# A change to a kernel

A Trainium2 kernel in raw Bass. Each change is traced through the code before it is run; then its result is given, and at the end why.

## The inputs

The reference program's inputs, by name, type and shape:

~~~text
x: float32 [4, 512, 128]
ctx_1024: float32 [4, 32, 128]
L0_xattn_wq: float32 [128, 128]
L0_xattn_bq: float32 [128]
L0_xattn_wk: float32 [128, 128]
L0_xattn_bk: float32 [128]
L0_xattn_wv: float32 [128, 128]
L0_xattn_bv: float32 [128]
L0_xattn_wo: float32 [128, 128]
L0_xattn_bo: float32 [128]
L0_ffn_Wr: float32 [128, 8]
L0_ffn_br: float32 [8]
L0_ffn_W_up: float32 [4, 128, 341]
L0_ffn_b_up: float32 [4, 341]
L0_ffn_W_down: float32 [8, 341, 128]
L0_ffn_b_down: float32 [8, 128]
L1_xattn_Wq: float32 [128, 128]
L1_xattn_Wkv: float32 [256, 128]
L1_xattn_Wout: float32 [128, 128]
L1_ffn_W1: float32 [8, 512, 128]
L1_ffn_b1: float32 [8, 512]
L1_ffn_W2: float32 [8, 128, 512]
L1_ffn_b2: float32 [8, 128]
~~~

## The kernel

This version passes the check below. Parts that the changes do not touch are left out, as marked.

~~~python
from contextlib import ExitStack
import numpy as np
import concourse.bass as bass
from concourse import mybir
B, SEQ, D = 4, 512, 128
KV = 32
P = 128
N_TOK = B * SEQ
TILES = N_TOK // P
TPB = SEQ // P
HEADS = (16, 8)
EXPERTS, GROUPS = 8, 4
CAP = N_TOK // EXPERTS
HALVES = CAP // P
F = int(D * 4 * (2.0 / 3.0))
FT = (F + P - 1) // P
BIAS_ROW = 96
F_LAST = BIAS_ROW
GEMMS, INTER = 8, 512
OT = INTER // P
TPG = TILES // GEMMS
BITS = 3
STEPS = 10
# ... lines 24 to 26 left out
ROW = D + EXPERTS
SLOT_B = 16
# ... lines 29 to 42 stand in the diff
I16, I32, U32 = mybir.dt.int16, mybir.dt.int32, mybir.dt.uint32
ALU = mybir.AluOpType
# ... lines 45 to 58 left out
class Chain:
    def __init__(self, engine, semaphore):
        self.engine, self.semaphore, self.count = engine, semaphore, 0
    def step(self, instruction):
        instruction.then_inc(self.semaphore, 1)
        self.count += 1
    def settle(self):
        self.engine.wait_ge(self.semaphore, self.count)
def build(nc, ins, out):
    with ExitStack() as ctx:
        def sb(name, shape, dt=F32):
            return ctx.enter_context(nc.sbuf_tensor(name, shape, dt))
        def sem(name):
            return ctx.enter_context(nc.semaphore(name))
        bank = [ctx.enter_context(nc.psum_tensor(f"bank{i}", [P, 512], F32)) for i in range(8)]
        TX = bank[0]
        ring = bank[1:4]
        score_bank = bank[4:6]
        ctx_bank, sum_bank = bank[6], bank[7]
        q1_bank = ctx_bank, sum_bank
        last_ctx, last_sum = ring[0], ring[1]
# ... lines 80 to 86 stand in the diff
        csm = sb("csm", [P, CSM_W], F16)
        ident_bf = sb("ident_bf", [P, P], BF16)
        c16 = sb("c16", [P, C16_W], F16)
        kbits = sb("kbits", [P, STEPS * 8], I32)
        csum = sb("csum", [P, CSUM_W])
        def k32(name):
            return c32[:, C32[name][0]:C32[name][1]]
# ... lines 94 to 107 left out
        w_up = sb("w_up", [P, GROUPS, FT, P])
        b_up = sb("b_up", [P, GROUPS, FT])
        w_down = sb("w_down", [P, EXPERTS, FT, D])
        w1 = sb("w1", [P, GEMMS, OT, D])
        w2t = sb("w2t", [P, GEMMS, OT, D])
        b1c = sb("b1c", [P, OT, 32])
        b2b = sb("b2b", [P, GEMMS, D])
        w21 = sb("w21", [P, GEMMS, D])
        c21 = sb("c21", [P, GEMMS, D])
        x_in = sb("x_in", [P, TILES, D])
        x_mid = sb("x_mid", [P, TILES, D])
        x_add = sb("x_add", [P, TILES, D])
        xn = sb("xn", [P, TILES, D])
# ... lines 121 to 132 left out
        k_bdr = sb("k_bdr", [P, B, 512], F32R)
        v_bd = sb("v_bd", [P, B, D])
        q_ab = sb("q_ab", [P, 2, SEQ])
        q_a, q_b = q_ab[:, 0, :], q_ab[:, 1, :]
        c_one = q_ab[:, :, :].rearrange("p a (g d) -> p (a g) d", d=D)
        q_t = [sb(f"q_t{i}", [P, SEQ]) for i in range(2)]
        q_tr = [sb(f"q_tr{i}", [P, SEQ], F32R) for i in range(2)]
        m_max = sb("m_max", [P, TPB, 16])
        m_hl = [sb(f"m_hl{i}", [P, TPB, 32], BF16) for i in range(2)]
        m_t = [sb(f"m_t{i}", [P, SEQ], BF16) for i in range(2)]
        probs_all = sb("probs", [P, 4, SEQ])
        probs = [probs_all[:, i, :] for i in range(4)]
# ... lines 145 to 151 left out
        weight = sb("weight", [P, TILES, EXPERTS])
# ... lines 153 to 156 left out
        pos_a = sb("pos_a", [P, TILES, EXPERTS])
# ... lines 158 to 172 left out
        slot_token = sb("slot_token", [P, HALVES * EXPERTS], I32)
        rows = (probs_all[:, :, :].rearrange("p a n -> p (a n)")[:, 0:SPARSE * HALVES * ROW]
# ... lines 175 to 181 stand in the diff
            home = (x_add, mid_one)[f]
# ... lines 183 to 189 stand in the diff
        load = {n: sem(f"load_{n}") for n in (
            "x0", "x1", "x2", "x3", "c32", "c32_first", "csm", "late", "kbits", "w_att0", "att1", "b_row",
# ... lines 192 to 196 left out
        log_ready, rough_ready, sum_pool = sem("log_ready"), sem("rough_ready"), sem("sum_pool")
# ... lines 198 to 200 left out
        xn_t_ready = [sem(f"xn_t_ready{n}") for n in range(4)]
# ... lines 202 to 237 left out
        att = [Attention(0), Attention(1)]
# ... lines 239 to 245 left out
        ids_place_psum, ids_slots_ready = sem("ids_place_psum"), sem("ids_slots_ready")
        dispatched = [sem(f"dispatched{i}") for i in range(2)]
        y_init = sem("y_init")
        gathered = [sem(f"gathered{i}") for i in range(SPARSE)]
        dense_up_psum, dense_mid, mid_ones = sem("dense_up_psum"), sem("dense_mid"), sem("mid_ones")
        dense_psum, dense_added = sem("dense_psum"), sem("dense_added")
        rows_psum, rows_t_ready = sem("rows_psum"), sem("rows_t_ready")
# ... lines 253 to 263 stand in the diff
            sem("fin_psum"), sem("fin_copied"), sem("fin_pool"), sem("fin_ready"))
# ... lines 265 to 268 left out
        def tok(ap):
            return ap.rearrange("(p t) d -> p t d", t=TILES)
# ... lines 271 to 283 left out
        def _(sp):
# ... lines 285 to 310 left out
            sp.wait_ge(zeroed, 1)
            for i in range(Y_BUFFERS):
                sp.dma_start(tok(y[i]), zero[:, None, :].to_broadcast([P, TILES, D])).then_inc(y_init, 16)
            for b in range(B):
                span = slice(TPB * b, TPB * (b + 1))
                wait_tokens_late(sp, 1, b)
# ... lines 317 to 332 stand in the diff
                else:
                    sp.wait_ge(fin_ready, TPB * (b - 1))
                sp.dma_start(out[:, TPB * b:TPB * (b + 1), :], xn[:, TPB * b:TPB * (b + 1), :]).then_inc(stored, 16)
            sp.wait_ge(stored, 16 * B)
        def pe_transpose_context(pe, L):
            pe.wait_ge(load["ctx"], 16)
            pe.wait_ge(load["c32_first"], 16)
            nc.tensor.transpose(score_bank[0][:, 0:P], ctx_rows[:, :], k32("ident")).then_inc(L.ctx_psum, 1)
        def pe_project_keys(pe, L):
            W = w_att[L.a]
            pe.wait_ge(load["w_att0" if L.a == 0 else "att1"], 16 * (1 + L.a))
            pe.wait_ge(att[0].ctx_t_ready, 1)
# ... lines 345 to 352 left out
                    last = nc.tensor.matmul(L.v_bank[:, b * P:(b + 1) * P], k32("ones"), k32("bv"),
                                            start=False, stop=True)
# ... lines 355 to 403 left out
        def pe_project_q(pe, L, n, b):
            pe.wait_ge(xn_t_ready[n], b + 1)
            for i in range(2):
                q_product(L, b, i, pe_fill(pe, L, use_q(L, b) + i)).then_inc(L.ring_filled, 1)
        def q_product(L, b, i, dst):
            rhs = xn_t[:, TPB * b:TPB * (b + 1), :].rearrange("p j t -> p (j t)")
# ... lines 410 to 415 stand in the diff
            per = 512 // width
            dst = pe_fill(pe, L, use_max(L, b) + i)
# ... lines 418 to 423 left out
        def pe_transpose_maxima(pe, L, n, b):
            rows_m = 2 * L.heads
            if b == B - 1:
                pe.wait_ge(xn_t_ready[n + 1], 1)
# ... lines 428 to 448 left out
        def pe_spread(pe, L, b):
            dst = last_sum if b == B - 1 else sum_bank
# ... lines 451 to 461 left out
        def pe_values(pe, L, b):
# ... lines 463 to 465 left out
            for summing in (False, True):
                if summing:
                    dst = last_sum if last_batch else sum_bank
                    if 1 <= b < B - 1:
                        pe.wait_ge(L.resid_done, b)
                else:
                    dst = last_ctx if last_batch else ctx_bank
                    if 1 <= b < B - 1:
                        pe.wait_ge(L.att_ready, b)
                if summing:
                    pe.wait_ge(load["csum"], 16)
# ... lines 477 to 495 left out
            last.then_inc(L.out_psum, 1)
# ... lines 497 to 503 stand in the diff
                else:
                    pe.wait_ge(L.k_bd_pool, b + 1 if L.a == 0 else b + 2)
            pe_transpose_tokens(pe, n, 0, TX)
# ... lines 507 to 509 left out
            if L.a == 0:
# ... lines 511 to 517 stand in the diff
            for g in range(2):
# ... lines 519 to 521 left out
            pe.wait_ge(load["csm"], 16)
            pe.wait_ge(ident_ready, 1)
            pe.wait_ge(L.v_bd_ready, 1)
            for b in range(B):
                pe_transpose_maxima(pe, L, n, b)
                if b == 0:
# ... lines 528 to 532 left out
                        pe_scores(pe, L, 0, g)
# ... lines 534 to 540 stand in the diff
                        pe_max_scores(pe, L, 1, g)
# ... lines 542 to 573 left out
            if aside is not None:
                aside()
            pe_project_out(pe, L, B - 1)
        def act_tokens(act, n, b, src):
# ... lines 578 to 584 stand in the diff
                act.wait_ge(L.q_ready, b + 1)
                nc.scalar.activation(q_tr[b % 2][:, :], q_t[b % 2][:, :], ACT.Copy).then_inc(L.qr_ready, 1)
# ... lines 587 to 589 left out
            if L.a == 0:
# ... lines 591 to 598 stand in the diff
                act.wait_ge(L.m_psum, b + 1)
                nc.scalar.activation(m_t[b % 2][0:rows_m, :], TX[:, :].bitcast(BF16)[0:rows_m, 0:SEQ],
                                     ACT.Copy).then_inc(L.m_t_ready, 1)
# ... lines 602 to 627 left out
        def dve_attention(dve, chain, L, n, resid, early):
            cos, sin = rope[L.a][:, 0, :], rope[L.a][:, 1, :]
            def query(b):
# ... lines 631 to 633 left out
                for i, (dst, table) in enumerate(((q_a, cos), (q_b, sin))):
                    if b == 1:
                        src, filled, read, count = q1_bank[i], L.q1_psum, L.q1_read, i + 1
                    else:
                        src, filled, read, count = ring[(u + i) % 3], L.ring_filled, L.ring_read, u + i + 1
# ... lines 639 to 668 left out
            def residual(b):
# ... lines 670 to 672 left out
                span = slice(TPB * b, TPB * (b + 1))
# ... lines 674 to 710 left out
        def act_rough(act, n, b):
            span = slice(TPB * b, TPB * (b + 1))
# ... lines 713 to 716 left out
        def dve_refine(dve, chain, n, b, batches=1):
            span = slice(TPB * b, TPB * (b + batches))
# ... lines 719 to 731 left out
        def pool_refine(pool, chain, n, b):
            ops = nc.gpsimd
            span = slice(TPB * b, TPB * (b + 1))
# ... lines 735 to 749 left out
        def pool_normalise(pool, chain, x, n, b):
# ... lines 751 to 753 left out
            span = slice(TPB * b, TPB * (b + 1))
# ... lines 755 to 759 left out
        def _(pool):
            chain = Chain(pool, pool_step)
            P_ = nc.gpsimd
# ... lines 763 to 778 left out
            pool.wait_ge(load["c32_first"], 16)
            pool.wait_ge(att[0].k_rot_ready, 1)
            four_heads(P_, att[0]).then_inc(att[0].k_bd_pool, 1)
            for b in range(1, B):
                if b > 1:
                    pool_normalise(pool, chain, x_in, 0, b)
                spread_keys(P_, att[0], b).then_inc(att[0].k_bd_pool, 1)
            pool.wait_ge(load["b_row"], 16)
            for b in range(B):
                P_.tensor_tensor(x_add[:, TPB * b:TPB * (b + 1), :], x_in[:, TPB * b:TPB * (b + 1), :],
                                 b_row[:, None, :].to_broadcast([P, TPB, D]), ALU.add).then_inc(bo_added, 1)
            for b in range(B - 1):
                pool_normalise(pool, chain, x_mid, 1, b)
            pool.wait_ge(att[0].scores_ready, B * att[0].hg)
            pool.wait_ge(xn_dve[1], TPB)
            keys(att[1])
            pool.wait_ge(att[0].out_psum, B)
            pool.wait_ge(att[1].k_bd_pool, 1 + B)
            for b in range(B):
                if b >= 1:
                    pool.wait_ge(mid_ones, b)
# ... lines 800 to 808 stand in the diff
                        rows[:, h * SPARSE + e, :], None, dispatch,
                        bass.IndirectOffsetOnAxis(ap=slot_token[:, c:c + 1].bitcast(U32), axis=0)).then_inc(gathered[e], 16)
            def add(e):
                pool.wait_ge(expert_ready, HALVES * (e + 1))
                earlier = Y_OF[:e].count(Y_OF[e])
                first = earlier == 0
                if first:
                    pool.wait_ge(y_init, 16 * Y_BUFFERS)
                else:
                    pool.wait_ge(added[Y_OF[e]], 16 * HALVES * earlier)
                for h in range(HALVES):
                    c = h * EXPERTS + e
                    P_.indirect_dma_start(
                        y[Y_OF[e]],
                        bass.IndirectOffsetOnAxis(ap=slot_token[:, c:c + 1].bitcast(U32), axis=0),
# ... lines 824 to 841 stand in the diff
                P_.tensor_tensor(x_add[:, TPB * b:TPB * (b + 1), :].rearrange("p (g t) d -> p g t d", t=TPG),
                                 x_mid[:, TPB * b:TPB * (b + 1), :].rearrange("p (g t) d -> p g t d", t=TPG),
                                 c21[:, 2 * b:2 * b + 2, :][:, :, None, :].to_broadcast([P, 2, TPG, D]),
                                 ALU.add).then_inc(x3c_ready, 1)
            def final(b):
                span = slice(TPB * b, TPB * (b + 1))
# ... lines 848 to 854 stand in the diff
            pool.wait_ge(moments_ready[3], B - 1)
            pool.wait_ge(xn_psum[2], B - 1)
            pool_centre(x_mid, slice(TPB * (B - 2), TPB * (B - 1))).then_inc(xn_pool[3], 1)
# ... lines 858 to 863 left out
        def _(act):
            def get(dst, src, name):
                act.dma_start(dst, src).then_inc(load[name], 16)
# ... lines 867 to 877 left out
            act.wait_ge(att[0].ctx_psum, 1)
            nc.scalar.activation(
                ctx_t[:, :, :, :],
                score_bank[0][:, 0:P].rearrange("p (b k) -> p b k", b=B)[:, :, None, :].to_broadcast([P, B, 4, KV]),
                ACT.Copy).then_inc(att[0].ctx_t_ready, 1)
            act_tokens(act, 0, 0, TX)
            act_rough(act, 0, 1)
            nc.scalar.activation(ident_bf[:, :], k32("ident"), ACT.Copy).then_inc(ident_ready, 1)
            act_attention(act, att[0], 0)
# ... lines 887 to 892 stand in the diff
            act.wait_ge(logit_ready, 1)
            nc.scalar.activation(l_exp[:, :, :], logit[:, :, :], ACT.Exp).then_inc(l_exp_ready, 1)
            load_table(ACT.Silu)
            act.wait_ge(att[0].out_psum, B)
            for u in range(DENSE_UPS):
                b, f = u // FT, u % FT
# ... lines 899 to 905 stand in the diff
            act.wait_ge(numbered, 1)
            act.wait_ge(onehot_ready, 1)
            for t in range(TILES // 2):
                nc.scalar.activation(onehot_b[:, t, :, :], onehot_b[:, t, :, :], ACT.Copy,
                                     scale=token_number[:, t:t + 1]).then_inc(numbered, 1)
            def copy_rows(e):
# ... lines 912 to 914 left out
                nc.scalar.activation(rows_t[e % 2][:, :], bank[e % 2][:, 0:CAP], ACT.Copy).then_inc(rows_t_ready, 1)
            copy_rows(0)
            for e in range(SPARSE):
# ... lines 918 to 920 left out
                if e >= 2:
                    act.wait_ge(down_psum, e - 1)
                pair = bank[2 + 2 * (e % 2)], bank[3 + 2 * (e % 2)]
                for f in range(FT):
                    n = P if f < FT - 1 else F_LAST
                    nc.scalar.activation(hidden[e % 2][0:n, f, :], pair[f // 2][0:n, (f % 2) * CAP:(f % 2 + 1) * CAP],
                                         ACT.Silu, bias=b_up[0:n, e // 2, f:f + 1]).then_inc(hidden_ready, 1)
            nc.scalar.preload_act_table_set(LN_EXP)
            act.wait_ge(c_psum, 2)
            for g in range(GEMMS):
# ... lines 931 to 940 stand in the diff
                                     ACT.Copy).then_inc(fin_copied, 1)
            for b, src in ((B - 2, TX), (B - 1, score_bank[1])):
# ... lines 943 to 946 left out
        def _(dve):
            chain = Chain(dve, dve_step)
            V = nc.vector
            dve.wait_ge(load["x0"], 16)
# ... lines 951 to 954 left out
            dve.wait_ge(load["x1"], 16)
            dve_moments(chain, 0, x_in, 1)
            dve_rotate_keys(dve, chain, att[0])
            def early0(step):
# ... lines 959 to 962 left out
                else:
                    dve.wait_ge(load[f"x{step}"], 16)
# ... lines 965 to 978 left out
            chain.step(V.reciprocal(l_sum[:, :], l_sum[:, :]))
            chain.settle()
            V.tensor_tensor(weight[:, :, :], l_exp[:, :, :], l_sum[:, :, None].to_broadcast([P, TILES, EXPERTS]),
                            ALU.mult).then_inc(weight_ready, 1)
# ... lines 983 to 994 stand in the diff
                tried, found, tokens, bits_type, value_type = ((cand_hi, hit_hi, weight_hi, I16, BF16) if upper else
                                                               (cand_w, hit_w, weight, I32, F32))
                after = hit_hi if s + 1 < UPPER_STEPS else hit_w
                base = found[s % 2][:, :, 0:1]
# ... lines 999 to 1025 left out
            V.tensor_tensor(picks[:, 0, 0:TILES, :], weight[:, :, :], limit, ALU.is_gt).then_inc(picks_ready, 1)
            V.tensor_tensor(picks[:, 1, 0:TILES, :], weight[:, :, :], limit, ALU.is_equal).then_inc(picks_ready, 1)
# ... lines 1028 to 1037 left out
            chain.step(V.tensor_tensor(pos_a[:, :, :], pos_k[:, 0, :, :], pos_k[:, 1, :, :], ALU.min))
            chain.settle()
            chain.step(V.tensor_scalar(pos_h[:, 0, :, :], pos_a[:, :, :], ROUND, ROUND, ALU.add, ALU.subtract))
# ... lines 1041 to 1048 stand in the diff
            token = k16("token").rearrange("p (t a e) -> p t a e", t=TILES, a=16)
            def onehot(dst, i, half):
                return V.tensor_tensor(dst[:, half, :, :],
# ... lines 1052 to 1058 left out
            V.tensor_tensor(onehot_b[:, second, :, :], onehot_b[:, second, :, :], token[:, second, :, :],
                            ALU.mult).then_inc(onehot_ready, 1)
            onehot(onehot_a, 0, second).then_inc(onehot_ready, 1)
            dve.wait_ge(ids_place_psum, 1)
# ... lines 1063 to 1092 stand in the diff
            dve_refine(dve, chain, 2, 0)
            for t in range(TPB):
                dve_normalise(x_in, 2, t)
# ... lines 1096 to 1099 left out
            def early2(step):
                if step in (1, 3):
                    b = 2 + step // 2
                    dve.wait_ge(sum_pool, b - 1)
# ... lines 1104 to 1110 left out
            for b in (B - 2, B - 1):
                dve.wait_ge(x3c_ready, b + 1)
                dve.wait_ge(fin_psum, b + 1)
                for j in range(TPB):
# ... lines 1115 to 1118 left out
                    V.scalar_tensor_tensor(xn[:, t, :], src[:, j * D:(j + 1) * D], rstd[:, t:t + 1],
                                           x_add[:, t, :], ALU.mult, ALU.add).then_inc(fin_ready, 1)
        @block.tensor
        def _(pe):
            def raise_clock(n):
                for _ in range(n):
                    nc.tensor.matmul(TX[:, 0:P], zero[:, :], zero[:, :], start=True, stop=True)
            pe.wait_ge(zeroed, 1)
            raise_clock(WARM0[0])
            pe_transpose_context(pe, att[0])
            raise_clock(WARM0[1])
# ... lines 1130 to 1162 stand in the diff
                    last = nc.tensor.matmul(bank[5][:, t * EXPERTS:(t + 1) * EXPERTS], xn_t[:, t, :], wr[:, 0:EXPERTS],
                                            start=False, stop=True, skip_group_check=True)
                return last
            pe.wait_ge(load["router"], 32)
            nc.tensor.matmul(bank[5][:, 0:TILES * EXPERTS], k32("ones"), br[:, :], start=True, stop=True,
                             skip_group_check=True)
# ... lines 1169 to 1177 left out
            def bias_rows(half):
                for k in range(OT):
                    for q in range(4):
                        g = 4 * half + q
                        last = nc.tensor.matmul(bank[4][32 * q:32 * q + 32, half * D:(half + 1) * D], b1c[:, k, :],
                                                w2t[:, g, k, :], start=(k == 0), stop=(k == OT - 1),
                                                skip_group_check=True)
# ... lines 1185 to 1191 stand in the diff
                for t in range(TILES):
                    for i, part in enumerate(counted_parts(s)):
                        if t == part.start:
                            pe.wait_ge(above_ready, 2 * s + 1 + i)
                    last = nc.tensor.matmul(bank[2][:, 0:CANDS * EXPERTS], ksm("ones"), above[:, :, t, :],
# ... lines 1197 to 1202 stand in the diff
            for t in range(TILES):
                last = nc.tensor.matmul(pre[:, :, t + 1:TILES + 1, :], ksm("ones"),
                                        picks[:, :, t:t + 1, :].to_broadcast([P, 2, TILES - t, EXPERTS]),
# ... lines 1206 to 1213 stand in the diff
                    pe.wait_ge(numbered, 1 + TILES // 2)
                last = nc.tensor.matmul(bank[6][:, 0:P], onehot_b[:, t, :, :], onehot_a[:, t, :, :],
                                        start=(t == 0), stop=(t == TILES - 1))
            last.then_inc(ids_place_psum, 1)
            pe.wait_ge(ids_slots_ready, 1)
            by_a = ids[:, :].rearrange("p (h l e) -> p l h e", h=HALVES, l=8)
            for l in range(8):
                last = nc.tensor.matmul(bank[7][:, 0:HALVES * EXPERTS].rearrange("p (h e) -> p h e", h=HALVES),
                                        k16("place")[:, l * P:(l + 1) * P], by_a[:, l, :, :],
# ... lines 1223 to 1229 stand in the diff
                    pe.wait_ge(dense_added, TPB * (3 + e))
                for h in range(HALVES):
                    last = nc.tensor.transpose(bank[e % 2][:, h * P:(h + 1) * P], rows[:, h * SPARSE + e, 0:D],
                                               k32("ident"))
                last.then_inc(rows_psum, 1)
            def up(e):
                pe.wait_ge(rows_t_ready, e + 1)
                if e >= 2:
                    pe.wait_ge(hidden_ready, FT * (e - 1))
                else:
                    pe.wait_ge(dense_added, TPB * (1 + e))
# ... lines 1241 to 1245 left out
            def down(e):
                if e >= 2:
                    pe.wait_ge(expert_ready, HALVES * (e - 1))
                pe.wait_ge(hidden_ready, FT * (e + 1))
# ... lines 1250 to 1253 left out
                last.then_inc(down_psum, 1)
# ... lines 1255 to 1257 left out
            for e in range(SPARSE):
                if e + 1 < SPARSE:
# ... lines 1260 to 1280 stand in the diff
                    pe.wait_ge(att[1].att_ready, B - 1)
                for j in range(TPB):
                    t = TPB * b + j
                    dst = last_sum if b == B - 1 and j >= TPB // 2 else fin_bank[b]
                    last = nc.tensor.matmul(dst[:, j * D:(j + 1) * D], xn_t[:, t, :], w21[:, t // TPG, :],
# ... lines 1286 to 1292 stand in the diff
            pe_transpose_tokens(pe, 3, B - 1, score_bank[1])
            combined_ffn(B - 1)
# ... lines 1295 to 1301 left out
        which, sign = e // 2, np.where(e % 2, 1.0, -1.0)
    else:
        freq = (f4(1.0) / np.power(f4(10000.0), np.arange(0, hd, 2, dtype=f4) / f4(hd))).astype(f4)
        which, sign = e % dim, np.where(e < dim, -1.0, 1.0)
# ... lines 1306 to 1353 left out
def kernel(**inputs):
# ... lines 1355 to 1366 left out
    w_up = np.pad(g["L0_ffn_W_up"], ((0, 0), (0, 0), (0, pad_f))).reshape(GROUPS, D, FT, P).transpose(1, 0, 2, 3)
    b_up = np.pad(g["L0_ffn_b_up"], ((0, 0), (0, pad_f))).reshape(GROUPS, FT, P).transpose(2, 0, 1)
    w_down = np.pad(g["L0_ffn_W_down"], ((0, 0), (0, pad_f), (0, 0))).reshape(EXPERTS, FT, P, D).transpose(2, 0, 1, 3).copy()
# ... lines 1370 to 1399 left out
~~~

## The check

Each version is built for the chip and then run in the instruction-level simulator with its race detector on. The run must end, and the outputs must be finite and agree with the reference within bounds. A version can fail by a data race, a semaphore race, a deadlock, NaN or inf, wrong values, a read of memory that it has not written, or a refusal by the build. The simulator fills memory that was never written with NaN and refuses most reads of bytes that still belong to an earlier tile.

## Change 1, to the kernel above

~~~diff
--- before.py
+++ after.py
@@ -29,14 +29,15 @@
 BELOW = (SLOT_B - 1) / 2
 ROUND = 1.5 * 2.0 ** 27
 EPS = 1e-5
-WARM0, WARM2 = (6, 4), 10
-KEEP_RAMP = 8, 8
+WARM0 = 6, 4
+KEEP_RAMP = 8
 Y_BUFFERS = 4
-DENSE = EXPERTS - 1
-SPARSE = EXPERTS - 1
-Y_OF = (0, 1, 2, 0, 1, 2, 3)
+SPARSE = EXPERTS - 2
+DENSE_GROUP = SPARSE // 2
+Y_OF = (0, 1, 0, 1, 2, 3)
 DENSE_UPS = B * FT
-DENSE_EARLY = 6
+WHILE_LN = 3
+DENSE_EARLY = 10
 LN_EXP = "natural_log_exp_and_others"
 F32, F32R = mybir.dt.float32, mybir.dt.float32r
 BF16, F16 = mybir.dt.bfloat16, mybir.dt.float16
@@ -80,7 +81,7 @@
         w21_bank = TX, ring[2]
         fin_bank = ring[2], ctx_bank, score_bank[0], ring[0]
         dense_ring = bank[0], bank[1], bank[6], bank[7]
-        dense_bank = bank[3], bank[4], bank[0], bank[1]
+        dense_bank = (bank[3], bank[4], bank[0], bank[1]), (bank[7], bank[2], bank[0], bank[1])
         dispatch = nc.dram_tensor("dispatch_rows", [N_TOK, ROW], F32).ap()
         y = [nc.dram_tensor(f"y{i}", [N_TOK, D], F32).ap() for i in range(Y_BUFFERS)]
         c32 = sb("c32", [P, C32_W])
@@ -175,7 +176,7 @@
                 .rearrange("p (c r) -> p c r", r=ROW))
         mid_last = (q_t[0], q_t[1], att_t[0], att_t[1])
         mid_one = sb("mid_one", [P, TILES, P])
-        dense_gate = sb("dense_gate", [P, TILES])
+        dense_gate = sb("dense_gate", [P, TILES, EXPERTS - SPARSE])
         def mid(b, f):
             if f == FT - 1:
                 return mid_last[b][:, :]
@@ -183,7 +184,12 @@
             return home[:, TPB * b:TPB * (b + 1), :].rearrange("p j t -> p (j t)")
         rows_t = [sb(f"rows_t{i}", [P, CAP]) for i in range(2)]
         hidden = [sb(f"hidden{i}", [P, FT, CAP]) for i in range(2)]
-        y_back = xn[:, :, :], mid_one[:, :, :], w1[:, :, :, :].rearrange("p g k d -> p (g k) d")[:, 0:TILES, :], x_add[:, :, :]
+        y_back = (xn[:, :, :], probs_all[:, :, :].rearrange("p a n -> p (a n)").rearrange("p (t d) -> p t d", d=D),
+                  w_down[:, 0:SPARSE, :, :].rearrange("p e f d -> p (e f) d")[:, 0:TILES, :])
+        def y_last(b):
+            if b == B - 1:
+                return x_add[:, TPB * b:TPB * (b + 1), :]
+            return w_up[:, :, :, :].rearrange("p g f d -> p (g f) d")[:, TPB * b:TPB * (b + 1), :]
         expert_out = xn_t[:, :, :].rearrange("p (e h) d -> p e h d", h=HALVES)
         zero = sb("zero", [P, D])
         table_probe = sb("table_probe", [P, 8])
@@ -253,11 +259,12 @@
         up_psum, hidden_ready = sem("up_psum"), sem("hidden_ready")
         down_psum, expert_ready = sem("down_psum"), sem("expert_ready")
         added = [sem(f"added{i}") for i in range(Y_BUFFERS)]
-        y_early = [sem(f"y_early{i}") for i in range(Y_BUFFERS - 1)]
+        y_early = [sem(f"y_early{i}") for i in range(Y_BUFFERS - 2)]
+        y_half = [sem(f"y_half{i}") for i in range(2)]
         y_loaded = [sem(f"y_loaded{b}") for b in range(B)]
         x2_ready = sem("x2_ready")
-        c_psum, c_one_ready, cb_psum, c21_ready = (
-            sem("c_psum"), sem("c_one_ready"), sem("cb_psum"), sem("c21_ready"))
+        c_psum, c_one_ready, cb_psum, c21_copied = (
+            sem("c_psum"), sem("c_one_ready"), sem("cb_psum"), sem("c21_copied"))
         w21_psum, w21_ready = sem("w21_psum"), sem("w21_ready")
         x3c_ready = sem("x3c_ready")
         fin_psum, fin_copied, fin_pool, fin_ready = (
@@ -317,16 +324,23 @@
                 sp.dma_start(tok(dispatch)[:, span, 0:D], xn[:, span, :]).then_inc(dispatched[0], 16)
             sp.wait_ge(weight_ready, 1)
             sp.dma_start(tok(dispatch)[:, :, D:ROW], weight[:, :, :]).then_inc(dispatched[1], 16)
-            for i in range(Y_BUFFERS - 1):
-                if i == 2:
-                    sp.wait_ge(w21_ready, GEMMS)
+            def wait_added(i):
                 sp.wait_ge(added[i], 16 * HALVES * Y_OF.count(i))
-                sp.dma_start(y_back[i], tok(y[i])).then_inc(y_early[i], 16)
-            i = Y_BUFFERS - 1
-            sp.wait_ge(added[i], 16 * HALVES * Y_OF.count(i))
+            wait_added(0)
+            sp.dma_start(y_back[0], tok(y[0])).then_inc(y_early[0], 16)
+            sp.wait_ge(expert_ready, HALVES * SPARSE)
+            wait_added(1)
+            sp.dma_start(y_back[1], tok(y[1])).then_inc(y_early[1], 16)
+            sp.wait_ge(down_psum, SPARSE)
+            wait_added(2)
+            for i in range(2):
+                span = slice(TILES // 2 * i, TILES // 2 * (i + 1))
+                sp.dma_start(y_back[2][:, span, :], tok(y[2])[:, span, :]).then_inc(y_half[i], 16)
+            sp.wait_ge(dense_psum, 2 * B)
+            wait_added(3)
             for b in range(B):
                 span = slice(TPB * b, TPB * (b + 1))
-                sp.dma_start(y_back[i][:, span, :], tok(y[i])[:, span, :]).then_inc(y_loaded[b], 16)
+                sp.dma_start(y_last(b), tok(y[3])[:, span, :]).then_inc(y_loaded[b], 16)
             for b in range(B):
                 if b < 2:
                     sp.wait_ge(fin_pool, b + 1)
@@ -410,6 +424,8 @@
             return nc.tensor.matmul(dst[:, :], w_att[L.a][:, (W_Q, W_QS)[i], :], rhs, start=True, stop=True)
         def pe_project_q1(pe, L, n, i):
             pe.wait_ge(xn_t_ready[n], 2)
+            if L.a == 1 and i == 0:
+                pe.wait_ge(c21_copied, 2)
             q_product(L, 1, i, q1_bank[i]).then_inc(L.q1_psum, 1)
         def pe_max_scores(pe, L, b, i):
             width = L.heads * KV
@@ -497,7 +513,7 @@
         def keep_clock(n, dst):
             for _ in range(n):
                 nc.tensor.matmul(dst[:, :], ksm("ones"), ksm("neg0"), start=True, stop=True)
-        def pe_attention(pe, L, n, aside):
+        def pe_attention(pe, L, n, aside, ramp=None):
             def keys_ready(b):
                 if L.a == 0 and b == 0:
                     pe.wait_ge(L.k_bd_dve, 1)
@@ -511,7 +527,7 @@
                 pe_project_values(pe, L)
             if L.a == 1:
                 pe_transpose_tokens(pe, n, 1, sum_bank)
-                keep_clock(KEEP_RAMP[0], TX)
+                ramp()
             keys_ready(0)
             for i in range(L.hg):
                 pe_max_scores(pe, L, 0, i)
@@ -534,7 +550,7 @@
                     for g in range(2, L.hg):
                         pe_subtract_maxima(pe, L, 0, g)
                     if L.a == 1:
-                        keep_clock(KEEP_RAMP[1], TX)
+                        keep_clock(KEEP_RAMP, TX)
                     pe_transpose_tokens(pe, n, 2, TX)
                     keys_ready(1)
                     for g in range(L.hg):
@@ -578,7 +594,7 @@
             act.wait_ge(xn_psum[n], b + 1)
             nc.scalar.activation(xn_t[:, TPB * b:TPB * (b + 1), :].rearrange("p j t -> p (j t)"), src[:, :],
                                  ACT.Copy).then_inc(xn_t_ready[n], 1)
-        def act_attention(act, L, n):
+        def act_attention(act, L, n, ramp=None):
             def tokens(b):
                 act_tokens(act, n, b, sum_bank if b == 1 else TX)
             def rounded_q(b):
@@ -591,8 +607,11 @@
                 rounded_q(0)
                 tokens(1)
             else:
+                ramp(0)
                 tokens(1)
+                ramp(1)
                 rounded_q(0)
+                ramp(2)
                 act_rough(act, n, 2)
             for b in range(B):
                 rows_m = 2 * L.heads
@@ -800,9 +819,9 @@
                 P_.memset(mid(b, FT - 1)[BIAS_ROW:P, :], 1.0).then_inc(mid_ones, 1)
             def gather(e):
                 if e == 0:
-                    pool.wait_ge(ids_slots_ready, 2)
                     pool.wait_ge(dispatched[0], 16 * B)
                     pool.wait_ge(dispatched[1], 16)
+                    pool.wait_ge(ids_slots_ready, 2)
                 for h in range(HALVES):
                     c = h * EXPERTS + e
                     P_.indirect_dma_start(
@@ -824,18 +843,18 @@
                         expert_out[:, e, h, :], None,
                         compute_op=ALU.bypass if first else ALU.add).then_inc(added[Y_OF[e]], 16)
             pool.wait_ge(mid_ones, B)
-            AHEAD = 6
-            for e in range(AHEAD):
+            for e in range(SPARSE):
                 gather(e)
             for e in range(SPARSE):
                 add(e)
-                if e + AHEAD < SPARSE:
-                    gather(e + AHEAD)
             pool.wait_ge(xn_dve[2], TPB)
             for b in range(2, B):
                 span = slice(TPB * b, TPB * (b + 1))
+                pool.wait_ge(y_half[1], 16)
+                chain.step(P_.tensor_tensor(x_in[:, span, :], x_in[:, span, :], y_back[2][:, span, :], ALU.add))
+                chain.settle()
                 pool.wait_ge(y_loaded[b], 16)
-                P_.tensor_tensor(x_in[:, span, :], x_in[:, span, :], x_add[:, span, :], ALU.add).then_inc(sum_pool, 1)
+                P_.tensor_tensor(x_in[:, span, :], x_in[:, span, :], y_last(b), ALU.add).then_inc(sum_pool, 1)
             for b in range(2, B):
                 pool_normalise(pool, chain, x_in, 2, b)
             def add_bias(b):
@@ -848,7 +867,11 @@
                 pool.wait_ge(fin_copied, b + 1)
                 pool.wait_ge(x3c_ready, b + 1)
                 P_.tensor_tensor(xn[:, span, :], xn[:, span, :], x_add[:, span, :], ALU.add).then_inc(fin_pool, 1)
-            pool.wait_ge(c21_ready, 2)
+            pool.wait_ge(c21_copied, 2)
+            for half in range(2):
+                chain.step(P_.tensor_tensor(c21[:, 4 * half:4 * half + 4, :], c21[:, 4 * half:4 * half + 4, :],
+                                            b2b[:, 4 * half:4 * half + 4, :], ALU.add))
+            chain.settle()
             for b in range(2):
                 pool_normalise(pool, chain, x_mid, 3, b)
                 add_bias(b)
@@ -887,6 +910,8 @@
             def combined(g):
                 act.wait_ge(w21_psum, g + 1)
                 nc.scalar.activation(w21[:, g, :], w21_bank[g % 2][:, 0:D], ACT.Copy).then_inc(w21_ready, 1)
+            for g in range(WHILE_LN):
+                combined(g)
             act_rough(act, 1, B - 1)
             act_tokens(act, 1, B - 2, ring[1])
             act_tokens(act, 1, B - 1, ring[0])
@@ -899,7 +924,7 @@
                 n = P if f < FT - 1 else F_LAST
                 act.wait_ge(dense_up_psum, u + 1)
                 nc.scalar.activation(mid(b, f)[0:n, :], dense_ring[u % 4][0:n, :], ACT.Silu,
-                                     bias=b_up[0:n, DENSE // 2, f:f + 1]).then_inc(dense_mid, 1)
+                                     bias=b_up[0:n, DENSE_GROUP, f:f + 1]).then_inc(dense_mid, 1)
             act.wait_ge(load["late"], 32)
             nc.scalar.activation(token_number[:, :], k16("token").rearrange("p (t n) -> p t n", t=TILES)[:, :, 0],
                                  ACT.Copy).then_inc(numbered, 1)
@@ -931,10 +956,19 @@
                 half = g // 4
                 nc.scalar.activation(c_one[:, g, :], bank[4][:, half * D:(half + 1) * D], ACT.Copy,
                                      scale=k32("crow")[:, g:g + 1]).then_inc(c_one_ready, 1)
-            for g in range(GEMMS):
-                combined(g)
+            combined(WHILE_LN)
             act_rough(act, 2, 0)
-            act_attention(act, att[1], 2)
+            def ramp(step):
+                if step == 0:
+                    act.wait_ge(w21_psum, GEMMS)
+                    nc.scalar.activation(w21[:, WHILE_LN + 1:GEMMS, :].rearrange("p g d -> p (g d)"), bank[5][:, :],
+                                         ACT.Copy).then_inc(w21_ready, 1)
+                else:
+                    half = step - 1
+                    act.wait_ge(cb_psum, half + 1)
+                    nc.scalar.activation(c21[:, 4 * half:4 * half + 4, :].rearrange("p g d -> p (g d)"),
+                                         (ring[2], ctx_bank)[half][:, :], ACT.Copy).then_inc(c21_copied, 1)
+            act_attention(act, att[1], 2, ramp)
             for b in range(2):
                 act.wait_ge(fin_psum, b + 1)
                 nc.scalar.activation(xn[:, TPB * b:TPB * (b + 1), :].rearrange("p j d -> p (j d)"), fin_bank[b][:, :],
@@ -983,12 +1017,6 @@
             dve.wait_ge(weight_ready, 1)
             dve.wait_ge(load["kbits"], 16)
             chain.step(V.tensor_copy(weight_hi[:, :, :], weight[:, :, :].bitcast(BF16)[:, :, 1:2 * EXPERTS:2]))
-            def bias_sum(half):
-                dve.wait_ge(load["late"], 32)
-                dve.wait_ge(cb_psum, half + 1)
-                V.tensor_tensor(c21[:, 4 * half:4 * half + 4, :].rearrange("p g d -> p (g d)"), bank[5 - 3 * half][:, :],
-                                b2b[:, 4 * half:4 * half + 4, :].rearrange("p g d -> p (g d)"),
-                                ALU.add).then_inc(c21_ready, 1)
             between = {1: lambda: dve_values(dve, att[1])}
             for s in range(STEPS):
                 upper = s < UPPER_STEPS
@@ -1041,8 +1069,8 @@
             chain.settle()
             chain.step(V.tensor_tensor(pos_h[:, 1, :, :], pos_a[:, :, :], pos_h[:, 0, :, :], ALU.subtract))
             chain.settle()
-            chain.step(V.scalar_tensor_tensor(dense_gate[:, :], pos_a[:, :, DENSE], float(CAP) - BELOW - 0.5,
-                                              weight[:, :, DENSE], ALU.is_lt, ALU.mult))
+            chain.step(V.scalar_tensor_tensor(dense_gate[:, :, :], pos_a[:, :, SPARSE:], float(CAP) - BELOW - 0.5,
+                                              weight[:, :, SPARSE:], ALU.is_lt, ALU.mult))
             dve.wait_ge(load["late"], 32)
             digits = [k16(name).rearrange("p (a e) -> p a e", e=EXPERTS)[:, None, :, :].to_broadcast([P, TILES // 2, 16, EXPERTS])
                       for name in ("iota_a", "iota_b")]
@@ -1063,30 +1091,44 @@
             V.tensor_tensor(ids[:, :], bank[6][:, 0:P], k32("expert"), ALU.mult).then_inc(ids_slots_ready, 1)
             dve.wait_ge(ids_place_psum, 2)
             V.tensor_copy(slot_token[:, :], bank[7][:, 0:HALVES * EXPERTS]).then_inc(ids_slots_ready, 1)
-            chain.settle()
-            for t in range(TILES):
-                b, j = t // TPB, t % TPB
-                if j == 0:
-                    dve.wait_ge(dense_psum, b + 1)
-                V.scalar_tensor_tensor(x_in[:, t, :], dense_bank[b][:, j * D:(j + 1) * D], dense_gate[:, t:t + 1],
-                                       x_mid[:, t, :], ALU.mult, ALU.add).then_inc(dense_added, 1)
-            for e in range(SPARSE):
+            def dense_sum(i, b, base):
+                dve.wait_ge(dense_psum, B * i + b + 1)
+                for j in range(TPB):
+                    t = TPB * b + j
+                    V.scalar_tensor_tensor(x_in[:, t, :], dense_bank[i][b][:, j * D:(j + 1) * D], dense_gate[:, t, i:i + 1],
+                                           base[:, t, :], ALU.mult, ALU.add).then_inc(dense_added, 1)
+            def scale_rows(e):
                 dve.wait_ge(down_psum, e + 1)
                 for h in range(HALVES):
                     V.tensor_scalar(expert_out[:, e, h, :], bank[6 + e % 2][:, h * D:(h + 1) * D],
                                     rows[:, h * SPARSE + e, D + e:D + e + 1], None, ALU.mult).then_inc(expert_ready, 1)
-            for half in range(2):
-                bias_sum(half)
+            def add_back(i):
+                dve.wait_ge(y_early[i], 16)
+                chain.step(V.tensor_tensor(x_in[:, :, :], x_in[:, :, :], y_back[i], ALU.add))
+                chain.settle()
+            chain.settle()
+            for b in range(B):
+                dense_sum(0, b, x_mid)
             dve.wait_ge(dense_added, TILES)
-            for i in range(Y_BUFFERS - 1):
-                dve.wait_ge(y_early[i], 16)
-                chain.settle()
-                chain.step(V.tensor_tensor(x_in[:, :, :], x_in[:, :, :], y_back[i], ALU.add))
+            dense_sum(1, 0, x_in)
+            for e in range(SPARSE - 1):
+                scale_rows(e)
+            dense_sum(1, 1, x_in)
+            scale_rows(SPARSE - 1)
+            dense_sum(1, 2, x_in)
+            dve.wait_ge(dense_added, TILES + 3 * TPB)
+            add_back(0)
+            dense_sum(1, 3, x_in)
+            dve.wait_ge(dense_added, 2 * TILES)
+            add_back(1)
+            dve.wait_ge(y_half[0], 16)
+            chain.step(V.tensor_tensor(x_in[:, 0:TILES // 2, :], x_in[:, 0:TILES // 2, :], y_back[2][:, 0:TILES // 2, :],
+                                       ALU.add))
             chain.settle()
             def sum_up(b):
                 span = slice(TPB * b, TPB * (b + 1))
                 dve.wait_ge(y_loaded[b], 16)
-                V.tensor_tensor(x_in[:, span, :], x_in[:, span, :], x_add[:, span, :], ALU.add).then_inc(x2_ready, 1)
+                V.tensor_tensor(x_in[:, span, :], x_in[:, span, :], y_last(b), ALU.add).then_inc(x2_ready, 1)
                 dve.wait_ge(x2_ready, b + 1)
                 dve_moments(chain, 2, x_in, b)
             sum_up(0)
@@ -1130,33 +1172,42 @@
             def combined(g):
                 if g == 0:
                     pe.wait_ge(load["ffn1"], 48)
-                if g >= 2:
+                    pe.wait_ge(xn_t_ready[1], 2)
+                if 2 <= g <= WHILE_LN:
                     pe.wait_ge(w21_ready, g - 1)
+                if g <= WHILE_LN:
+                    dst = w21_bank[g % 2][:, 0:D]
+                else:
+                    dst = bank[5][:, (g - WHILE_LN - 1) * D:(g - WHILE_LN) * D]
                 for k in range(OT):
-                    last = nc.tensor.matmul(w21_bank[g % 2][:, 0:D], w1[:, g, k, :], w2t[:, g, k, :],
-                                            start=(k == 0), stop=(k == OT - 1))
+                    last = nc.tensor.matmul(dst, w1[:, g, k, :], w2t[:, g, k, :], start=(k == 0), stop=(k == OT - 1))
                 last.then_inc(w21_psum, 1)
-            pe_attention(pe, att[0], 0, None)
+            pe_attention(pe, att[0], 0, lambda: combined(0))
+            for g in range(1, WHILE_LN):
+                combined(g)
             def dense_up(u):
                 b, f = u // FT, u % FT
                 if u == 0:
                     pe.wait_ge(load["experts"], 48)
                 if u >= 4:
                     pe.wait_ge(dense_mid, u - 3)
-                nc.tensor.matmul(dense_ring[u % 4][:, :], w_up[:, DENSE // 2, f, :],
+                nc.tensor.matmul(dense_ring[u % 4][:, :], w_up[:, DENSE_GROUP, f, :],
                                  xn_t[:, TPB * b:TPB * (b + 1), :].rearrange("p j t -> p (j t)"),
                                  start=True, stop=True).then_inc(dense_up_psum, 1)
-            def dense_down(t):
+            def dense_down(i, t):
                 b, j = t // TPB, t % TPB
                 pe.wait_ge(dense_mid, FT * (b + 1))
-                if t == 0:
+                if i == 0 and t == 0:
                     pe.wait_ge(mid_ones, B)
                     pe.wait_ge(att[1].v_bd_ready, 1)
                 for f in range(FT):
-                    last = nc.tensor.matmul(dense_bank[b][:, j * D:(j + 1) * D], mid(b, f)[:, j * P:(j + 1) * P],
-                                            w_down[:, DENSE, f, :], start=(f == 0), stop=(f == FT - 1))
+                    last = nc.tensor.matmul(dense_bank[i][b][:, j * D:(j + 1) * D], mid(b, f)[:, j * P:(j + 1) * P],
+                                            w_down[:, SPARSE + i, f, :], start=(f == 0), stop=(f == FT - 1))
                 if j == TPB - 1:
                     last.then_inc(dense_psum, 1)
+            def dense_down_batch(i, b):
+                for t in range(TPB * b, TPB * (b + 1)):
+                    dense_down(i, t)
             def route(b):
                 pe.wait_ge(xn_t_ready[1], b + 1)
                 for t in range(TPB * b, TPB * (b + 1)):
@@ -1185,7 +1236,7 @@
                 last.then_inc(c_psum, 1)
             def bias_everywhere(half):
                 pe.wait_ge(c_one_ready, 4 * (half + 1))
-                nc.tensor.matmul(bank[5 - 3 * half][:, :], k32("ones"),
+                nc.tensor.matmul((ring[2], ctx_bank)[half][:, :], k32("ones"),
                                  c_one[:, 4 * half:4 * half + 4, :].rearrange("p g d -> p (g d)"),
                                  start=True, stop=True).then_inc(cb_psum, 1)
             for s in range(STEPS):
@@ -1197,6 +1248,8 @@
                                             start=(t == 0), stop=(t == TILES - 1))
                 last.then_inc(counted, 1)
                 dense_up(s + 1)
+                if STEPS - TPB <= s:
+                    dense_down(0, s - (STEPS - TPB))
             pe.wait_ge(picks_ready, 2)
             pre = bank[5][:, 0:2 * (TILES + 1) * EXPERTS].rearrange("p (k t e) -> p k t e", k=2, t=TILES + 1)
             nc.tensor.matmul(pre, ksm("tri"), picks[:, :, :, :], start=True, stop=True)
@@ -1206,8 +1259,8 @@
                                         start=False, stop=True, skip_group_check=True)
             last.then_inc(prefix_ready, 1)
             dense_up(DENSE_UPS - 1)
-            for t in range(DENSE_EARLY):
-                dense_down(t)
+            for t in range(TPB, DENSE_EARLY):
+                dense_down(0, t)
             for t in range(TILES):
                 if t % 8 == 0:
                     pe.wait_ge(onehot_ready, 2 if t == 0 else 4)
@@ -1223,7 +1276,9 @@
                                         start=(l == 0), stop=(l == 7))
             last.then_inc(ids_place_psum, 1)
             for t in range(DENSE_EARLY, TILES):
-                dense_down(t)
+                dense_down(0, t)
+            pe.wait_ge(ids_slots_ready, 2)
+            dense_down_batch(1, 0)
             def transpose_rows(e):
                 pe.wait_ge(gathered[e], 16 * HALVES)
                 if e < 2:
@@ -1260,21 +1315,23 @@
                     up(e + 1)
                 if e + 2 < SPARSE:
                     transpose_rows(e + 2)
+                if e == 1:
+                    pe.wait_ge(dense_added, TILES + TPB)
+                if e == SPARSE - 1:
+                    dense_down_batch(1, 1)
                 down(e)
-            pe.wait_ge(hidden_ready, FT * SPARSE)
+            for b in range(2, B):
+                dense_down_batch(1, b)
             for half in range(2):
                 bias_rows(half)
-            for g in range(4):
+            for g in range(WHILE_LN, GEMMS):
                 combined(g)
-            bias_everywhere(0)
-            for g in range(4, GEMMS):
-                combined(g)
-            bias_everywhere(1)
-            pe.wait_ge(expert_ready, HALVES * SPARSE)
-            pe.wait_ge(w21_ready, GEMMS)
-            pe.wait_ge(c21_ready, 2)
-            pe.wait_ge(y_loaded[0], 16)
-            raise_clock(WARM2)
+            def ramp():
+                pe.wait_ge(w21_ready, WHILE_LN + 1)
+                for half in range(2):
+                    bias_everywhere(half)
+                pe.wait_ge(w21_ready, WHILE_LN + 2)
+                pe.wait_ge(c21_copied, 1)
             def combined_ffn(b):
                 pe.wait_ge(xn_t_ready[3], b + 1)
                 if b == 1:
@@ -1286,7 +1343,7 @@
                                             start=True, stop=True)
                     if j == TPB - 1 or (b == B - 1 and j == TPB // 2 - 1):
                         last.then_inc(fin_psum, 1)
-            pe_attention(pe, att[1], 2, lambda: combined_ffn(0))
+            pe_attention(pe, att[1], 2, lambda: combined_ffn(0), ramp)
             combined_ffn(1)
             pe_transpose_tokens(pe, 3, B - 2, TX)
             combined_ffn(B - 2)
~~~

### Trace

1. The diff, in order.
- Constants: `SPARSE` becomes 6, so experts 6 and 7 are dense. `Y_OF` is (0,1,0,1,2,3), `WHILE_LN` 3, `DENSE_EARLY` 10, and `WARM2` goes.
- `dense_bank` becomes two rows: (3,4,0,1) and (7,2,0,1). `dense_gate` gains an expert axis.
- `y_back` moves onto `xn`, `probs_all` and `w_down`. `y_last` uses `w_up` and the tail of `x_add`.
- Semaphores: `y_half` and `c21_copied` are new; `c21_ready` goes.
- SP reads y back with new waits.
- PE: `pe_project_q1` waits on `c21_copied`, and `pe_attention` takes `ramp`. Dense downs are spread out, `combined` is split around layer 0, and `bias_everywhere` moves into `ramp()`.
- ACT: three early `combined`, one later, and a three-step `ramp`.
- Pool: six gathers up front, the y2 and y3 sums, and the addition of `b2b` to `c21`.
- DVE: `bias_sum` is gone; `dense_sum`, `scale_rows` and `add_back` are interleaved.

2. Sizes. `rows` needs 6*2*136 = 1632 of 2048 floats. `y_back[1]` is 2048 = 16*128. `w_down[:, 0:6]` gives 18 tiles and 16 are taken, so experts 6 and 7 are untouched. `w_up` has 4*3 = 12 tiles and `y_last(0..2)` takes all 12. `DENSE_GROUP` = 3 is the group of both experts 6 and 7. Shapes agree.

3. Are the homes of the y read-backs dead when SP writes them? `rows` is last read by `scale_rows(5)`, and `expert_ready` 12 covers it. `w_down` 0..5 is last read by `down(5)`, covered by `down_psum` 6. `w_up` and `x_add` batch 3 (`mid(3,0)`) are covered by `sp.wait_ge(dense_psum, 2 * B)` = 8, since 4+4 batches increment it. The `added` targets are 64, 64, 32, 32, matching `Y_OF` counts 2,2,1,1. These close.

4. Dense downs. At s = 6..9, t = 0..3 go to bank 3 after `dense_mid` 3. ACT issued its copies of `combined(0..2)` before any `dense_mid`, and the Trainium skill's PSUM page calls ScalarE's queue strict FIFO, so the bank 3 read is behind. t = 8, 9 use bank 0 after `dense_mid` 9, which counts u = 8, the last user of `dense_ring[0]`. The second set:
- (1,0) goes to bank 7 after `ids_slots_ready` 2. `down(1)` refills bank 7 only after `dense_added` 20 = 16+4.
- (1,1) goes to bank 2 at e = 5. `down(4)` had waited `hidden_ready` 15, so ACT has read `up(4)`.
- (1,2) and (1,3) go to banks 0 and 1. `up(4)` and `up(5)` had waited `rows_t_ready` 5 and 6.

DVE waits `dense_psum` 5, 6, 7, 8 in that order and PE produces them in that order. No cycle appears.

5. DVE sums. `dense_sum(1,0)` follows `dense_added` 16. `add_back(0)` follows 28 = 16+12 and settles. `dense_sum(1,3)` comes next, then 32, then `add_back(1)`. Pool touches `x_in` batches 2 and 3 after `xn_dve[2]` 4, later on DVE. Each read of `x_in` has a wait behind it.

6. `combined`. The removed `pe.wait_ge(hidden_ready, FT * SPARSE)` is replaced by the same count 18 inside `down(5)`. g = 3 goes to bank 3 after `w21_ready` 2. g = 4..7 fill columns 0..511 of bank 5, each group of four matmuls closed before the next `start`, so clearing the written-bits loses nothing. ACT copies 512 columns to `w21[:, 4:8]`, giving `w21_ready` = 5. For the early g = 0 in TX, the banks of `pe_project_out` and the last token transposes are in left-out lines; nothing printed contradicts it.

7. Ramp waits. PE waits `w21_ready` 4, issues two bias matmuls to ring[2] and bank 6, then waits `w21_ready` 5 and `c21_copied` 1. ACT does `ramp(0)` (`w21_psum` 8), `tokens(1)` (transposed on PE before `ramp()`), `ramp(1)`, `rounded_q(0)`, `ramp(2)`. `pe_project_q1` with i = 0 waits `c21_copied` 2 before refilling bank 6. Bank 5 is read before the scores. The PSUM side is ordered and does not hang.

8. What does `bias_everywhere` read from SBUF at its new place? `c_one[:, 4 * half:4 * half + 4, :]`. And `c_one` is `q_ab[:, :, :].rearrange("p a (g d) -> p (a g) d", d=D)`: 2*4 = 8 tiles. So half 0 is exactly `q_a`, and half 1 is exactly `q_b`. Who else writes `q_ab`? `query(b)` on DVE: `enumerate(((q_a, cos), (q_b, sin)))`, sourced for b = 0 from the ring after `ring_filled`.

9. Where is the layer 1 projection for batch 0 relative to `ramp()`? The lines after `ramp()` are printed: `keys_ready(0)`, then `pe_max_scores(pe, L, 0, i)`. The maxima need batch 0's rounded q, which ACT makes after `q_ready` 1, which DVE gives after `ring_filled`. So `pe_project_q(.., 0)` must be issued before `ramp()`, in the left-out lines 507 to 509. Afterwards PE transposes batch 1 and waits for its tokens and `w21_ready` 4; only then come the two bias matmuls.

10. Does anything hold DVE's batch 0 query until those matmuls finish? Before the change, `bias_everywhere` preceded `pe_attention`, hence preceded `ring_filled`, and `bias_sum` on DVE waited `cb_psum` 2. Both orders are gone. Now `cb_psum` is waited on in printed code only by ACT, in `ramp(1)` and `ramp(2)`. ACT's `rounded_q(0)` comes after `ramp(1)`, but it consumes `q_ready`; it does not hold back the DVE write to `q_a` or `q_b`. `c21_copied` is waited on by PE and Pool only. Unchanged left-out DVE lines cannot name `c21_copied`, and a wait there on `c21_copied` 2 would hang anyway, since `ramp(2)` follows `q_ready`.

11. By hand: `project_q` i = 0 raises `ring_filled` to 1. DVE may at once write x*cos into `q_a`, and at 2 write x*sin into `q_b`. PE meanwhile is at the batch 1 transpose or at `w21_ready`. The matmul of half 0 then reads `q_a` with no semaphore path in either direction. If DVE is first, `c21` also takes rotated queries in place of the bias.

12. Other new access: Pool adds `b2b` into `c21` after `c21_copied` 2 and settles before `add_bias`. It is SBUF only, legal for that engine. `xn_t` as `expert_out` uses 12 of 16 tiles, and its DMAs are complete before `y_loaded`.

13. Weighing. Banks, counts and y homes close. The unclosed item is `c_one` sharing `q_ab` with the first layer 1 query while `bias_everywhere` now runs after that query's trigger. The missing order does not depend on schedule; wrong numbers would only follow it. The remaining doubt is an unseen `cb_psum` wait on DVE. The forecast is a data race on `q_ab` between the PE read and the DVE write.

Verdict before the run: it fails with a data race (chance of passing: 10 in 100).

### Result

The version failed with a data race.

~~~text
RaceCondition: Single-core race (core 0)
READ(q_ab) without proper synchronization with prior op WRITE(q_ab) which is DVE instruction #292, but this READ is only synchronized with DVE instructions through #291.
Prior Instruction I-1240 : DVE TensorTensor wait:S[ring_filled_1]>=1 out=[dt.float32@q_ab_set:[[1024, 128], [1, 512]]] in=[dt.float32@bank1_set:[[512, 128], [1, 512]], dt.float32@rope1_set:[[1024, 128], [1, 512]]] op=AluOpType.mult  update:S[ring_read_1]++1
Current Instruction I-2390 :  PE Matmult wait:S[c_one_ready]>=4 out=[dt.float32@bank3_set:[[512, 128], [1, 512]]] in=[dt.float32@q_ab_set:[[1024, 128], [1, 512]], dt.float32@c32_set+288:[[808, 128], [1, 128]]] start_tensor_calc=True stop_tensor_calc=True tile_size=(128, 128) tile_position=(0, 0)  update:S[cb_psum]++1
~~~

## Trying a fix

Steps 8 to 11 found it: I-1240, DVE #292, writes q_a on ring_filled_1 >= 1, while I-2390, bias_everywhere(0) into bank3, is ordered only through DVE #291. Moving c_one to w_down's last eight tiles, dead before c_psum, adds no wait.

~~~diff
--- before.py
+++ after.py
@@ -136,5 +136,5 @@
         q_ab = sb("q_ab", [P, 2, SEQ])
         q_a, q_b = q_ab[:, 0, :], q_ab[:, 1, :]
-        c_one = q_ab[:, :, :].rearrange("p a (g d) -> p (a g) d", d=D)
+        c_one = w_down[:, :, :, :].rearrange("p e f d -> p (e f) d")[:, TILES:TILES + GEMMS, :]
         q_t = [sb(f"q_t{i}", [P, SEQ]) for i in range(2)]
         q_tr = [sb(f"q_tr{i}", [P, SEQ], F32R) for i in range(2)]
~~~

w_down has 8 * 3 = 24 tiles; y_back[2] takes 0 to 15, c_one takes 16 to 23. PE reads experts 5, 6 and 7 before bias_rows, and ACT writes c_one only after c_psum 2, so the new home is ordered and both halves leave q_ab. The risks are a left-out alias of w_down and a second race later in layer 1 that the first hid. Both seem modest. Chance of passing: 82 in 100.

The patched version passed the check.

The pass confirms that moving `c_one` closes the race and that no second fault showed in the simulator; the patched version was not run on a chip. It cures the fault: the bytes are no longer shared, for half 0 and half 1 alike, and no wait is added. It gives up no overlap and no part of the change, only the last eight tiles of `w_down` as free space. The forecast's two doubts, an alias of `w_down` in left-out lines and a later race, did not show.

## Why change 1 failed

Before the change, program order on PE protected these lines: both `bias_everywhere` calls stood before `pe_attention`, so the reads preceded the projection that triggers the query. The rule that decides the case comes from the Trainium skill's overview page: engines run in parallel and synchronise only through semaphores. A chip could be harmed, since the matmul can sum rotated queries and corrupt `c21` (not run).

The trace in hindsight. The forecast was right, and by the true cause. Steps 8 to 11 decided it. Step 9 inferred from printed waits that batch 0's projection lies in left-out lines before `ramp()`; the wait of the prior operation in the message agrees. Step 10 left open an unseen DVE wait on `cb_psum`; the message shows that no wait orders the pair. Step 6 left the early `combined(0)` in TX resting on left-out lines; the pass of the patched version, which keeps it, shows no fault there in the simulator.

To carry over. When a matmul is moved later past the start of another phase, expand the views behind its SBUF operands and check that the next writer of those bytes is still ordered after it, directly or through other waits. Look closely when that order came from the old place in the engine's program, or from a wait that was removed with another block.
